# A change to a kernel

A Trainium2 kernel in raw Bass. Each change is traced through the code before it is run; then its result is given, and at the end why.

## The inputs

From the reference program:

~~~python
kernel_name = 'mk_perceiver_d1_seqx_r2_18a80c'
~~~

The reference program's inputs, by name, type and shape:

~~~text
x: float32 [4, 128, 512]
ctx_768: float32 [4, 2048, 384]
L0_xattn_Wq: float32 [512, 512]
L0_xattn_bq: float32 [512]
L0_xattn_Wk: float32 [384, 512]
L0_xattn_bk: float32 [512]
L0_xattn_Wv: float32 [384, 512]
L0_xattn_bv: float32 [512]
L0_attn_W_dq: float32 [512, 128]
L0_attn_W_uq: float32 [128, 512]
L0_attn_q_ln_g: float32 [128]
L0_attn_q_ln_b: float32 [128]
L0_attn_W_dkv: float32 [512, 128]
L0_attn_W_ukv: float32 [128, 1024]
L0_attn_kv_ln_g: float32 [128]
L0_attn_kv_ln_b: float32 [128]
L0_attn_W_o: float32 [512, 512]
L0_ffn_gate_w: float32 [16, 512]
L0_ffn_bias_e: float32 [16]
L0_ffn_up_w: float32 [16, 256, 512]
L0_ffn_down_w: float32 [16, 512, 256]
L0_ffn_shared_up: float32 [1024, 512]
L0_ffn_shared_down: float32 [512, 1024]
~~~

## The kernel

This version passes the check below. Parts that the changes do not touch are left out, as marked.

~~~python
from contextlib import ExitStack
import math
import numpy as np
import concourse.bass as bass
from concourse import mybir
P = 128
F32 = mybir.dt.float32
F32R = mybir.dt.float32r
U8 = mybir.dt.uint8
I32 = mybir.dt.int32
ALU = mybir.AluOpType
ACT = mybir.ActivationFunctionType
AX = mybir.AxisListType
SHARED_BLOCKS = 4
def layer_program(nc, x, ctx_in, ctxT_in, wqT, wkT, wv, wd, wu, woT, experts, bq, bk, bv, gate, bias_e,
                  gammas_betas, out):
    NB, S, D = x.shape
    NKEY, TD = ctx_in.shape[1:]
    DC = D // P
    TC = TD // P
    CHUNK = 512
    KT = CHUNK // P
    NCH = NKEY // CHUNK
    G = NB * NCH
    HEADS = 16
    DH = D // HEADS
    ROWS = P // DH
    HT = HEADS // ROWS
    NX = experts.shape[0]
    NE = gate.shape[2]
    NSH = NX - NE
    IC = 2
    HALF = DC * IC * P
    T = NB * S
    GROUPS, PER, TOP_GROUPS, TOP_K, ROUTED_SCALE = 4, 4, 2, 4, 2.5
    EPS = 1e-5
    SLOT = P // 2
    NQ = P // SLOT
    MORE = T // SLOT - 1
    NS = (T * TOP_K + NE * (SLOT - 1)) // SLOT
    NG = -(-NS // NQ)
    GS = NE // NQ
    ND = NQ * (NG - GS)
    NK = TOP_K * NB
    XSCALE = float(D) ** -0.5
    HSCALE = float(DH) ** -0.5
    RING, RING_T = 3, 4
    NW = 5
    W_V, W_D, W_O = range(2, NW)
    TDB = TD + 2
    assert S == P and HALF == IC * D and NE == GROUPS * PER and wd.shape[2] == 2 * P
    assert NB == 4 and HT == 4 and ROWS == 4 and NCH == KT == 4 and NSH == SHARED_BLOCKS
    with ExitStack() as es:
        def sb(name, shape, dt=F32):
            return es.enter_context(nc.sbuf_tensor(name, shape, dt))
        def at(name, shape, offset, dt=F32):
            return nc.alloc_sbuf_tensor_at(name, shape, dt, offset=offset)
        def f32(ap):
            return ap.bitcast(F32)
        def sem(name):
            return es.enter_context(nc.semaphore(name))
# ... lines 62 to 65 left out
        earlier = sb("earlier", [P, NE, NE])
# ... lines 67 to 88 left out
        raw_at = -(-nc.sbuf_base // 32) * 32
# ... lines 90 to 124 left out
        RING_B, S_B, QK_B, WV_B, CT_B, W_B = ((RING + RING_T) * KT * TD * 4, 2 * NKEY * 4, 2 * TC * T * 4, 2 * TC * D * 4,
                                              4 * TC * CHUNK * 4, 4 * HALF * 4)
        EXPERT_B = 2 * HALF * 4
# ... lines 128 to 136 left out
        def wx_place(e):
            return wx_at + e * EXPERT_B
# ... lines 139 to 148 left out
        UW = at("UW", [P, 4 * HALF], uw_at, F32R)
        DW = at("DW", [P, 4 * HALF], dw_at, F32R)
# ... lines 151 to 162 left out
        def hwT(u):
            even = hwT_first if u < NB * ROWS // 2 else hwT_last
            return (even, hwT_odd)[u % 2][:, u % ROWS // 2, :]
        def aT(b, i):
            return (aT_first if b < NB // 2 else aT_last)[:, i, :]
# ... lines 168 to 176 left out
        def u_part(e, i):
            return u_w[e][i] if e < 2 else uw2[e - 2][:, i, :]
        def d_part(e, i):
            return d_w[e][i] if e < 2 else dw2[e - 2][:, i, :]
        def inner(first, second, e, m):
            return (first if e < 2 else second)[:, e % 2, m, :]
        WX = at("WX", [P, NE * 2 * HALF], wx_at)
        NXS, NYS = 4, 3
# ... lines 185 to 194 left out
        NL = NYS
# ... lines 196 to 200 left out
        B_END = (0, 5, 6, 3)
# ... lines 202 to 209 left out
        after = [qk_at + QK_B]
        def small(name, shape, dt=F32):
            o = after[0]
            after[0] += -(-math.prod(shape[1:]) // 8) * 32
            assert after[0] <= wx_place(8)
            return at(name, shape, o, dt)
        r_exp = small("r_exp", [P, NB, NE])
        r_sel = small("r_sel", [P, NB, NE])
        r_pos = small("r_pos", [P, NB, NE])
        r_is = small("r_is", [P, TOP_K, NB * NE])
        r_one, r_sco, r_sc, r_msk, r_rank = (small(f"r_{n}", [P, NB, NE]) for n in ("one", "sco", "sc", "msk", "rank"))
        r_w, r_cw = r_one, r_sc
        r_gs, r_gr, r_gm = (small(f"r_{n}", [P, NB, GROUPS]) for n in ("gs", "gr", "gm"))
        r_sum = small("r_sum", [P, NB])
        r_nt, r_base, r_end, r_from, r_back = (small(f"r_{n}", [P, NE]) for n in ("nt", "base", "end", "from", "back"))
        pos4, row4, group4, cw4 = (small(n, [P, NK]) for n in ("pos4", "row4", "group4", "cw4"))
        pos_int, row_int = (small(n, [P, NK], I32) for n in ("pos_int", "row_int"))
        r_c1 = at("r_c1", [P, NB, NE, NE], raw_at)
        r_c2 = at("r_c2", [P, NB, NE, NE], raw_at + 4096)
        r_g1 = at("r_g1", [P, NB, GROUPS, GROUPS], raw_at)
        r_g2 = at("r_g2", [P, NB, GROUPS, GROUPS], raw_at + 256)
        r_pair = at("r_pair", [P, NB * GROUPS, 6], raw_at + 512)
        s_exp = at("s_exp", [P, ND], raw_at + 4096)
        s_ent, s_free = (at(n, [P, NG], raw_at + 4352 + 128 * i) for i, n in enumerate(("s_ent", "s_free")))
        s_int = at("s_int", [P, NG], raw_at + 4608, I32)
        in_row = at("in_row", [P, NK, P], uw_at)
        in_group = at("in_group", [P, NK, 2 * NG], uw_at + 8192)
        r_eq = at("r_eq", [P, NK, NG], uw_at + 8192 + 3072)
        r_at = at("r_at", [P, TOP_K, NB * NE], uw_at + 8192 + 3072 + 1536)
        r_more = at("r_more", [P, NE, MORE], uw_at + 8192 + 3072 + 1536 + 1024)
        r_ended = at("r_ended", [P, ND, NE], uw_at + 8192 + 3072 + 1536 + 1024 + 512)
        x_rows = nc.dram_tensor("x_rows", (T, D), F32, kind="Internal").ap()
        y_rows = nc.dram_tensor("y_rows", (T * TOP_K + NG * P, D), F32, kind="Internal").ap()
        bank = [es.enter_context(nc.psum_tensor(f"bank{i}", [P, 512], F32)) for i in range(8)]
# ... lines 244 to 253 left out
        LO_V, LO_D, LO_O = 1, 2, 3
# ... lines 255 to 265 left out
        lg_mm, rexp_ok, sel_ok, cnt_mm, cnt_ok, ent_ok, ent_mm, idx_ok = (sem(n) for n in (
            "lg_mm", "rexp_ok", "sel_ok", "cnt_mm", "cnt_ok", "ent_ok", "ent_mm", "idx_ok"))
        up_mm, relu_ok, sq_ok, g_ok, acc_mm, base_ok, y_out = (sem(n) for n in (
            "up_mm", "relu_ok", "sq_ok", "g_ok", "acc_mm", "base_ok", "y_out"))
# ... lines 270 to 281 left out
        dve_link, pool_link = sem("dve_link"), sem("pool_link")
        IN_SLOT = (2, 1)
        NSMALL = 5
        def tok(b):
            return slice(b * S, (b + 1) * S)
        LAG = 5
        POST = NCH - 1 + LAG + 1
        U_STEP = POST + 4
        UNITS = NB * ROWS
        WO_STEP = U_STEP + ROWS - 1 + 3
        STEPS = WO_STEP + NCH * (NB - 1) + 3
        B_S, B_W, B_O, B_POST, B_A = 2, 3, 4, 5, 7
        B_ACC, B_UP = (1, B_O, B_A, B_S), ((B_POST, 0), (6, B_W))
        def rows_bank(b):
            return 1 if b < NB // 2 else B_S
        FIRST = 2
        HT_TOK = T // 2
        UP_SPLIT, DOWN_SPLIT = (25, 26), (28, 30)
        UP_STEP = ((26, 27), (28, 28))
        DOWN_STEP = ((30, 31), (31, 32))
        B_XT, B_H, B_HT, B_Y = (0, B_POST), (6, B_W), (1, B_O), (B_A, B_S)
        def half_bank(e, h):
            return B_UP[e][0] if h else B_POST
        def half(h):
            return slice(h * HT_TOK, (h + 1) * HT_TOK)
        def s_bank(g):
            return (B_S, 1)[g % 2]
        def hs_bank(u):
            return 0 if u % 2 else 6
        def batch_at(step, first):
            b, r = divmod(step - first, NCH)
            return b if r == 0 and 0 <= b < NB else None
        def unit_at(step, lag):
            u = step - U_STEP - lag
            return u if 0 <= u < UNITS else None
# ... lines 317 to 321 left out
        def _(sp):
# ... lines 323 to 329 left out
            def load_chunk(g):
                b, c = divmod(g, NCH)
                if g >= RING:
                    sp.wait_ge(o_mm, g - RING + 1)
                src = ctx_in[b, c * CHUNK:(c + 1) * CHUNK, :].rearrange("(p k) t -> p k t", k=KT)
                sp.dma_start(ring[:, g % RING], src).then_inc(ctx_at[g % RING], 16)
            def load_chunk_T(g):
                if g >= RING_T:
                    sp.wait_ge(cTlo_ok, TC * (g - RING_T + 1))
                sp.dma_start(ring_T[:, g % RING_T], ctxT_in[g].rearrange("p (t n) -> p t n", t=TC)).then_inc(ctxT_at[g % RING_T], 16)
            def load_item(n, src, cols):
                sp.dma_start(raw[:, n % 2, 0:cols], src.rearrange("p c n -> p (c n)")).then_inc(raw_in[n % 2], 16)
# ... lines 342 to 364 left out
            def load_expert(e):
                n = 2 * HALF if e < NSH - 1 else HALF
                sp.dma_start(raw[:, e % 2, 0:n], experts[e, :, 0:n]).then_inc(raw_in[e % 2], 16)
            sp.wait_ge(w_lo, LO_O)
            load_expert(0)
            load_expert(1)
            def load_routed(e):
                o = e * 2 * HALF
                sp.dma_start(WX[:, o:o + 2 * HALF], experts[NSH + e]).then_inc(wx_in[e // NQ], 16)
            sp.wait_ge(o_mm, G)
            for e in (0, 1, 2):
                load_routed(e)
            for e in range(FIRST):
                sp.wait_ge(u_lo, e + 1)
                sp.wait_ge(d_lo, e + 1)
                load_expert(e + FIRST)
            sp.wait_ge(wo_mm, NB)
            load_routed(10)
            load_routed(11)
            sp.wait_ge(up_mm, IC * FIRST + IC)
            load_routed(3)
            sp.wait_ge(up_mm, IC * NSH)
            load_routed(8)
            sp.wait_ge(acc_mm, FIRST)
            load_routed(4)
            load_routed(5)
            sp.wait_ge(ent_mm, 1)
            load_routed(12)
            sp.wait_ge(idx_ok, 1)
            load_routed(7)
            sp.wait_ge(acc_mm, FIRST + 1)
            load_routed(6)
            for e in (9, 13, 14, 15):
                load_routed(e)
            sp.wait_ge(up_copied, NG - GS)
            sp.dma_start(d3_w[:].rearrange("p m d -> p (m d)"), experts[NSH - 1, :, HALF:2 * HALF]).then_inc(d3_in, 16)
            sp.wait_ge(zeros_out, 16 * NL)
            for i in range(NYS):
                sp.wait_ge(ys_out[i], 16 * len(range(i, NG - NL, NYS)))
            for b in range(NB):
                y = y_rows[b * P * TOP_K:(b + 1) * P * TOP_K, :].rearrange("(p k) d -> p k d", k=TOP_K)
                for i in range(2):
# ... lines 407 to 412 left out
        def _(pool):
            nc.gpsimd.memset(ident[:], 0.0).then_inc(pool_link, 1)
            nc.gpsimd.memset(upper[:], 0.0).then_inc(pool_link, 1)
            nc.gpsimd.memset(earlier[:], 1.0).then_inc(pool_link, 1)
            nc.gpsimd.memset(lowest[:], -3.4e38).then_inc(consts, 1)
            nc.gpsimd.memset(mhalf[:], -0.5).then_inc(consts, 1)
# ... lines 419 to 426 left out
            pool.wait_ge(consts, 5)
            def numbers_of(dst, pattern, base=0, by_partition=0):
                return nc.gpsimd.iota(dst[:], pattern, base=base, channel_multiplier=by_partition, allow_small_or_imprecise_dtypes=True)
            numbers_of(slot_no, [[1, ND]])
# ... lines 431 to 433 left out
            def inverse_root(n):
                pool.wait_ge(var_ok, n + 1)
                nc.gpsimd.tensor_tensor(rstd[:, n:n + 1], var[:, n:n + 1], mhalf[:, 0:1], ALU.pow).then_inc(rstd_ok, 1)
# ... lines 437 to 441 left out
            for step in range(1, STEPS):
# ... lines 443 to 447 left out
                if (u := unit_at(step, 1)) is not None:
# ... lines 449 to 451 left out
                    rd = hrd[:, b, r * HT:(r + 1) * HT].unsqueeze(2).to_broadcast([P, HT, P])
                    nc.gpsimd.tensor_tensor(w3, w3, rd, ALU.mult).then_inc(hw_ok, 1)
                if (b := batch_at(step, WO_STEP)) is not None:
                    n = norm_no["last", b]
# ... lines 456 to 466 left out
            def gather_rows(s):
                if s >= NXS:
                    pool.wait_ge(xsT_mm, s - NXS + 1)
                nc.gpsimd.indirect_dma_start(
                    out=xs[:, s % NXS, :], out_offset=None, in_=x_rows,
                    in_offset=bass.IndirectOffsetOnAxis(ap=from_row[:, s:s + 1], axis=0),
                ).then_inc(xs_in[s % NXS], 16)
            def scatter_rows(s):
                pool.wait_ge(ys_ok, s + 1)
                nc.gpsimd.indirect_dma_start(
                    out=y_rows, out_offset=bass.IndirectOffsetOnAxis(ap=to_row[:, s:s + 1], axis=0),
                    in_=ys[:, s % NYS, :], in_offset=None,
                ).then_inc(ys_out[s % NYS], 16)
            for b in range(NB):
                pool.wait_ge(rows_out[b], 16)
            pool.wait_ge(idx_ok, 1)
            pool.wait_ge(u_lo_pool, 1)
            for s in range(NXS):
# ... lines 485 to 500 left out
        def _(act_e):
            copy = nc.scalar.copy
            def item_hi(n, dst, cols):
                act_e.wait_ge(raw_in[n % 2], 16 * (n // 2))
                copy(dst, raw[:, n % 2, 0:cols]).then_inc(w_hi, 1)
            def up_hi(e):
                act_e.wait_ge(raw_in[e % 2], (e // 2 + IN_SLOT[e % 2] + 1) * 16)
                copy(u_part(e, 0), raw[:, e % 2, 0:HALF]).then_inc(u_hi, 1)
            def down_hi(e):
                copy(d_part(e, 0), raw[:, e % 2, HALF:2 * HALF]).then_inc(d_hi, 1)
            def rows_hi(n, b, src):
                act_e.wait_ge(xT_mm, n + 1)
                copy(xT_h[:, :, tok(b)], src[:, :].rearrange("p (c t) -> p c t", c=DC)).then_inc(xhi_ok, 1)
            def chunk_hi(g, t):
                if t == 0:
                    act_e.wait_ge(ctxT_at[g % RING_T], 16 * (g // RING_T + 1))
                if g >= 2 and t == 0:
                    act_e.wait_ge(s_mm, g - 1)
                copy(cT[:, g % 2, 0, t, :], ring_T[:, g % RING_T, t, :]).then_inc(cThi_ok, 1)
            def squares(e):
                for m in range(IC):
                    a = act[:, e % 2, m, :]
                    act_e.wait_ge(up_mm, IC * e + m + 1)
                    act_e.wait_ge(g_ok, FIRST + e % 2 + 1)
                    nc.scalar.activation(a, bank[B_UP[e % 2][m]][:], ACT.Relu).then_inc(relu_ok, 1)
                    act_e.wait_ge(relu_ok, IC * e + m + 1)
                    if e == NSH - 1:
                        nc.scalar.activation(act3[:, m, :], a, ACT.Square).then_inc(sq_ok, 1)
                    else:
                        nc.scalar.activation(inner(gh, gh2, e, m), a, ACT.Square)
                        nc.scalar.activation(a, a, ACT.Square).then_inc(sq_ok, 1)
            def squares_half(e, h):
                k = FIRST * h + e + 1
                a = act[:, e, :, half(h)]
                act_e.wait_ge(up_mm, k)
                nc.scalar.activation(a, bank[half_bank(e, h)][:].rearrange("p (m t) -> p m t", m=IC), ACT.Relu).then_inc(relu_ok, 1)
                act_e.wait_ge(relu_ok, k)
                nc.scalar.activation(gh[:, e, :, half(h)], a, ACT.Square)
                nc.scalar.activation(a, a, ACT.Square).then_inc(sq_ok, 1)
            def query_key_hi(h):
                act_e.wait_ge(wqk_in[h], 32)
                copy(wq_h[:, h * D:(h + 1) * D], raw[:, 0, h * D:(h + 1) * D]).then_inc(wq_hi, 1)
                copy(wk2[:, 0, h, 0:TD], raw[:, 1, h * TD:(h + 1) * TD]).then_inc(wk_hi, 1)
# ... lines 544 to 560 left out
            def chunk_weights(b, c):
                act_e.wait_ge(xnb_ok, b + 1)
                w = sc[:, b % 2, c * CHUNK:(c + 1) * CHUNK]
                nc.scalar.activation(w, w, ACT.Exp, bias=xnb[:, b:b + 1], scale=XSCALE,
                                     accum_out=xden[:, NCH * b + c:NCH * b + c + 1]).then_inc(w_ok, 1)
# ... lines 566 to 651 left out
            def group_hidden(g):
                act_e.wait_ge(hs_up, g + 1)
                if g >= 2:
                    act_e.wait_ge(hsT_mm, g - 1)
                nc.scalar.activation(hs[:, g % 2, :], bank[B_H[g % 2]][:, 0:IC * P], ACT.Relu).then_inc(hs_ok, 1)
            def group_hidden_T(g):
                act_e.wait_ge(hsT_mm, g + 1)
                if g >= 2:
                    act_e.wait_ge(ys_mm, g - 1)
                nc.scalar.activation(hsT[:, g % 2, :], bank[B_HT[g % 2]][:, 0:IC * P], ACT.Square).then_inc(hsT_ok, 1)
            def group_results(g):
                act_e.wait_ge(ys_mm, g + 1)
                if g >= NYS:
                    act_e.wait_ge(ys_out[g % NYS], 16 * (g // NYS))
                y = ys if g < NG - NL else ys_h
                nc.scalar.activation(y[:, g % NYS, :], bank[B_Y[g % 2]][:], ACT.Identity,
                                     scale=s_cw[:, g:g + 1]).then_inc(ys_ok, 1)
            act_e.wait_ge(idx_ok, 1)
            for g in range(NG + 2):
                if g < NG:
# ... lines 672 to 677 left out
        def _(dve):
            V_ = nc.vector
            links = [0]
            def link(ins):
                links[0] += 1
                ins.then_inc(dve_link, 1)
                dve.wait_ge(dve_link, links[0])
            def item_lo(n, hi, lo, cols):
                dve.wait_ge(w_hi, n - W_V + 1)
                V_.tensor_tensor(lo, raw[:, n % 2, 0:cols], f32(hi), ALU.subtract).then_inc(w_lo, 1)
            def up_lo(e):
                dve.wait_ge(u_hi, e + 1)
                V_.tensor_tensor(u_part(e, 1), raw[:, e % 2, 0:HALF], f32(u_part(e, 0)), ALU.subtract).then_inc(u_lo, 1)
            def down_lo(e):
                dve.wait_ge(d_hi, e + 1)
                V_.tensor_tensor(d_part(e, 1), raw[:, e % 2, HALF:2 * HALF], f32(d_part(e, 0)), ALU.subtract).then_inc(d_lo, 1)
            def moments(n, b):
                link(V_.bn_stats(stats[:, n, :], res[:, b, :]))
                link(V_.bn_aggr(mv[:, n, :], stats[:, n, :]))
                V_.tensor_scalar(var[:, n:n + 1], mv[:, n, 1:2], EPS, None, ALU.add).then_inc(var_ok, 1)
            def normalise(n, b):
                if n >= 2:
                    dve.wait_ge(xT_mm, n - 1)
                    kind, before = order[n - 2 - NB][1:] if n - 2 >= NB else ("first", 0)
                    if kind == "last":
                        dve.wait_ge(rows_out[before], 16)
                dve.wait_ge(rstd_ok, n + 1)
                V_.tensor_scalar(xn[:, n % 2, :], res[:, b, :], mv[:, n, 0:1], rstd[:, n:n + 1],
                                 ALU.subtract, ALU.mult).then_inc(xn_ok, 1)
            def rows_lo(n, b, src):
                dve.wait_ge(xhi_ok, n + 1)
                V_.tensor_tensor(xT_l[:, :, tok(b)], src[:, :].rearrange("p (c t) -> p c t", c=DC),
                                 f32(xT_h[:, :, tok(b)]), ALU.subtract).then_inc(xlo_ok, 1)
            def mask_and_max(u, between=lambda: None):
                b, r = divmod(u, ROWS)
                s3 = bank[hs_bank(u)][:].rearrange("p (j k) -> p j k", j=HT)
                dve.wait_ge(hs_mm, u + 1)
                link(V_.scalar_tensor_tensor(out=masked[:].rearrange("p (j k) -> p j k", j=HT), in0=s3, scalar=0.0,
                                             in1=upper[:].unsqueeze(1).to_broadcast([P, HT, P]), op0=ALU.is_equal, op1=ALU.max))
                link(V_.copy_predicated(bank[hs_bank(u)][:], masked[:], lowest[:, 0:1].to_broadcast([P, HT * P])))
                between()
                V_.tensor_reduce(out=hnb[:, b, r * HT:(r + 1) * HT], in_=s3, op=ALU.max, axis=AX.X,
                                 negate=True).then_inc(hnb_ok, 1)
            def inverse_sums(u):
                b, r = divmod(u, ROWS)
                dve.wait_ge(exp_ok, u + 1)
                V_.reciprocal(hrd[:, b, r * HT:(r + 1) * HT], hden[:, b, r * HT:(r + 1) * HT]).then_inc(hrd_ok, 1)
            def gated(e):
                for m in range(IC):
                    dve.wait_ge(sq_ok, IC * e + m + 1)
                    V_.tensor_tensor(inner(gl, gl2, e, m), act[:, e % 2, m, :], f32(inner(gh, gh2, e, m)), ALU.subtract).then_inc(g_ok, 1)
            def gated_half(e, h):
                dve.wait_ge(sq_ok, FIRST * h + e + 1)
                V_.tensor_tensor(gl[:, e, :, half(h)], act[:, e, :, half(h)], f32(gh[:, e, :, half(h)]), ALU.subtract).then_inc(g_ok, 1)
            def flat(t):
                return t[:].rearrange("p b e -> p (b e)")
            def ranks(dst, c1, c2, v, n):
                mine = v[:].unsqueeze(3).to_broadcast([P, NB, n, n])
                other = v[:].unsqueeze(2).to_broadcast([P, NB, n, n])
                V_.tensor_tensor(c1[:], other, mine, ALU.is_gt)
                link(V_.tensor_tensor(c2[:], other, mine, ALU.is_equal))
                link(V_.tensor_tensor(c2[:], c2[:], earlier[:, 0:n, 0:n].unsqueeze(1).to_broadcast([P, NB, n, n]), ALU.mult))
                link(V_.tensor_tensor(c1[:], c1[:], c2[:], ALU.add))
                link(V_.tensor_reduce(out=dst[:], in_=c1[:], op=ALU.add, axis=AX.X))
            def routing(between):
                dve.wait_ge(rexp_ok, NB)
                link(V_.tensor_scalar(flat(r_one), flat(r_exp), 1.0, None, ALU.add))
                link(V_.reciprocal(flat(r_sco), flat(r_one)))
                link(V_.tensor_tensor(r_sc[:], r_sco[:], bias_s[:].unsqueeze(1).to_broadcast([P, NB, NE]), ALU.add))
                v = r_sc[:].rearrange("p b (g e) -> p (b g) e", g=GROUPS)
                V_.tensor_tensor(r_pair[:, :, 0:3], v[:, :, 0:3], v[:, :, 1:4], ALU.add)
                V_.tensor_tensor(r_pair[:, :, 3:5], v[:, :, 0:2], v[:, :, 2:4], ALU.add)
                link(V_.tensor_tensor(r_pair[:, :, 5:6], v[:, :, 0:1], v[:, :, 3:4], ALU.add))
                link(V_.tensor_reduce(out=flat(r_gs), in_=r_pair[:], op=ALU.max, axis=AX.X))
                ranks(r_gr, r_g1, r_g2, r_gs, GROUPS)
                link(V_.tensor_scalar(flat(r_gm), flat(r_gr), float(TOP_GROUPS), None, ALU.is_lt))
                link(V_.tensor_tensor(r_msk[:].rearrange("p b (g e) -> p (b g) e", g=GROUPS), v,
                                      flat(r_gm).unsqueeze(2).to_broadcast([P, NB * GROUPS, PER]), ALU.mult))
                between()
                ranks(r_rank, r_c1, r_c2, r_msk, NE)
                V_.tensor_scalar(flat(r_sel), flat(r_rank), float(TOP_K), None, ALU.is_lt).then_inc(sel_ok, 1)
                dve.wait_ge(sel_ok, 1)
            def weights():
                link(V_.tensor_tensor(flat(r_w), flat(r_sel), flat(r_sco), ALU.mult))
                link(V_.tensor_reduce(out=r_sum[:], in_=r_w[:], op=ALU.add, axis=AX.X))
                link(V_.tensor_scalar(r_sum[:], r_sum[:], 1e-20, None, ALU.add))
                link(V_.reciprocal(r_sum[:], r_sum[:]))
                V_.scalar_tensor_tensor(out=r_cw[:], in0=r_w[:], scalar=ROUTED_SCALE, in1=r_sum[:].unsqueeze(2).to_broadcast([P, NB, NE]),
                                        op0=ALU.mult, op1=ALU.mult)
                link(V_.tensor_tensor(r_is[:], flat(r_rank).unsqueeze(1).to_broadcast([P, TOP_K, NB * NE]),
                                      place_no[:].unsqueeze(2).to_broadcast([P, TOP_K, NB * NE]), ALU.is_equal))
                by_place(cw4, r_cw)
            def by_place(dst, values):
                link(V_.tensor_tensor(r_at[:], r_is[:], flat(values).unsqueeze(1).to_broadcast([P, TOP_K, NB * NE]), ALU.mult))
                link(V_.tensor_reduce(out=dst[:], in_=r_at[:].rearrange("p k (b e) -> p (k b) e", b=NB), op=ALU.add, axis=AX.X))
            def rows_of_groups():
                counts = bank[B_A][:, NB * NE:NB * NE + NE]
                dve.wait_ge(cnt_mm, 1)
                dve.wait_ge(numbers, 2)
                link(V_.tensor_tensor(r_more[:], counts.unsqueeze(2).to_broadcast([P, NE, MORE]),
                                      filled[:].unsqueeze(1).to_broadcast([P, NE, MORE]), ALU.is_gt))
                link(V_.tensor_reduce(out=r_nt[:], in_=r_more[:], op=ALU.add, axis=AX.X))
                link(V_.tensor_tensor(r_c1[:, 0], r_nt[:].unsqueeze(1).to_broadcast([P, NE, NE]), earlier[:], ALU.mult))
                link(V_.tensor_reduce(out=r_base[:], in_=r_c1[:, 0], op=ALU.add, axis=AX.X))
                link(V_.tensor_scalar(r_from[:], r_base[:], float(NE - 1), float(SLOT), ALU.add, ALU.mult))
                V_.tensor_tensor(r_back[:], own_row[:], r_from[:], ALU.subtract)
                number = bank[B_A][:, 0:NB * NE].rearrange("p (b e) -> p b e", b=NB)
                link(V_.tensor_tensor(r_pos[:], r_from[:].unsqueeze(1).to_broadcast([P, NB, NE]), number, ALU.add))
                own = r_msk[:]
                link(V_.scalar_tensor_tensor(out=own, in0=number, scalar=float(SLOT), in1=r_back[:].unsqueeze(1).to_broadcast([P, NB, NE]),
                                             op0=ALU.is_lt, op1=ALU.mult))
                V_.tensor_tensor(r_pos[:], r_pos[:], own, ALU.add).then_inc(cnt_ok, 1)
                dve.wait_ge(cnt_ok, 1)
                by_place(pos4, r_pos)
                link(V_.tensor_copy(pos_int[:], pos4[:]))
                link(V_.tensor_scalar(row_int[:], pos_int[:], P - 1, None, ALU.bitwise_and))
                link(V_.tensor_copy(row4[:], row_int[:]))
                link(V_.tensor_tensor(group4[:], pos4[:], row4[:], ALU.subtract))
                V_.tensor_tensor(in_row[:], row_no[:].unsqueeze(1).to_broadcast([P, NK, P]),
                                 row4[:].unsqueeze(2).to_broadcast([P, NK, P]), ALU.is_equal)
                link(V_.tensor_tensor(r_eq[:], group_row[:].unsqueeze(1).to_broadcast([P, NK, NG]),
                                      group4[:].unsqueeze(2).to_broadcast([P, NK, NG]), ALU.is_equal))
                V_.tensor_tensor(in_group[:, :, 0:NG], r_eq[:], entry_no[:].rearrange("p k b -> p (k b)").unsqueeze(2).to_broadcast([P, NK, NG]), ALU.mult)
                V_.tensor_tensor(in_group[:, :, NG:2 * NG], r_eq[:], cw4[:].unsqueeze(2).to_broadcast([P, NK, NG]),
                                 ALU.mult).then_inc(ent_ok, 1)
            def slot_experts():
                link(V_.tensor_tensor(r_end[:], r_base[:], r_nt[:], ALU.add))
                link(V_.tensor_tensor(r_ended[:], slot_no[:].unsqueeze(2).to_broadcast([P, ND, NE]),
                                      r_end[:].unsqueeze(1).to_broadcast([P, ND, NE]), ALU.is_ge))
                link(V_.tensor_reduce(out=s_exp[:], in_=r_ended[:], op=ALU.add, axis=AX.X))
                link(V_.tensor_scalar(slot_expert[:], s_exp[:], float(NE - 1), None, ALU.min))
            def group_entries():
                dve.wait_ge(ent_mm, 1)
                V_.tensor_copy(s_cw[:], bank[B_POST][:, NG:2 * NG])
                link(V_.tensor_copy(s_ent[:], bank[B_POST][:, 0:NG]))
                V_.tensor_scalar(s_int[:], s_ent[:], 1.0, 0.0, ALU.subtract, ALU.max)
                link(V_.scalar_tensor_tensor(out=s_free[:], in0=s_ent[:], scalar=0.0, in1=spare_row[:], op0=ALU.is_equal, op1=ALU.mult))
                V_.tensor_scalar(s_token[:], s_ent[:, NG - NL:NG], 0.0, -float(T), ALU.is_equal, ALU.mult)
                V_.tensor_scalar(from_row[:], s_int[:], 2, None, ALU.logical_shift_right)
                V_.scalar_tensor_tensor(out=to_row[:], in0=s_ent[:], scalar=1.0, in1=s_free[:],
                                        op0=ALU.subtract, op1=ALU.add).then_inc(idx_ok, 1)
                dve.wait_ge(idx_ok, 1)
                link(V_.tensor_copy(s_row[:], from_row[:, NG - NL:NG]))
                link(V_.tensor_tensor(s_token[:], s_token[:], s_row[:], ALU.add))
            def query_lo(h):
                dve.wait_ge(wq_hi, h + 1)
                V_.tensor_tensor(wq_l[:, h * D:(h + 1) * D], raw[:, 0, h * D:(h + 1) * D], f32(wq_h[:, h * D:(h + 1) * D]),
                                 ALU.subtract).then_inc(wq_lo_ok, 1)
            def first_moments(b):
                dve.wait_ge(x_in[b], 16)
                moments(b, b)
# ... lines 829 to 851 left out
            def chunk_lo(g, t):
                dve.wait_ge(cThi_ok, TC * g + t + 1)
                V_.tensor_tensor(cT[:, g % 2, 1, t, :], ring_T[:, g % RING_T, t, :], f32(cT[:, g % 2, 0, t, :]),
                                 ALU.subtract).then_inc(cTlo_ok, 1)
# ... lines 856 to 864 left out
            def small_parts():
                dve.wait_ge(small_in, 16 * NSMALL)
                link(V_.tensor_copy(gate_h[:], gate_s[:]))
                V_.tensor_tensor(gate_l[:], gate_s[:], f32(gate_h[:]), ALU.subtract).then_inc(small_ok, 1)
                V_.tensor_tensor(res[:], res[:], bv_s[:].unsqueeze(1).to_broadcast([P, NB, D]), ALU.add).then_inc(bv_ok, 1)
            def query_constants():
                dve.wait_ge(c_mm, 1)
                link(V_.tensor_reduce(out=ccol[:], in_=bank[3][:, 0:2 * NB].rearrange("p (b i) -> p b i", b=NB), op=ALU.add, axis=AX.X))
                V_.tensor_scalar(ccol[:], ccol[:], bias4[:, TC:TC + 1], None, ALU.add).then_inc(c_ok, 1)
                dve.wait_ge(c_ok, 1)
            for step in range(1, STEPS):
# ... lines 876 to 915 left out
                if 0 <= g < G:
# ... lines 917 to 922 left out
                    if c == NCH - 1:
                        dve.wait_ge(s_ok, g + 1)
                        link(V_.reduce_max(xm[:, b:b + 1], xmax[:, NCH * b:NCH * (b + 1)], AX.X))
                        V_.tensor_scalar(xnb[:, b:b + 1], xm[:, b:b + 1], -XSCALE, None, ALU.mult).then_inc(xnb_ok, 1)
                if U_STEP <= step < G:
                    chunk_lo(step, 2)
# ... lines 929 to 948 left out
                if (b := batch_at(step, POST - 1)) is not None:
# ... lines 950 to 953 left out
                    if b >= 1:
                        dve.wait_ge(oT_mm, b)
                    V_.tensor_scalar(onorm[:], bank[B_O][:, 0:TD], xrd[:, b:b + 1], None, ALU.mult).then_inc(o_ok, 1)
                if (b := batch_at(step, WO_STEP)) is not None:
                    dve.wait_ge(wo_mm, b + 1)
# ... lines 959 to 963 left out
                if unit_at(step, 0) == UNITS - 1:
                    inverse_sums(UNITS - 1)
                for e in range(FIRST):
                    if step == UP_STEP[e][1] + 2:
                        gated_half(e, 0)
                    if step == UP_SPLIT[e]:
                        up_lo(e)
                    if step == DOWN_SPLIT[e]:
                        down_lo(e)
            routing(lambda: gated_half(0, 1))
            gated_half(1, 1)
            weights()
            gated(FIRST)
            rows_of_groups()
            slot_experts()
            group_entries()
            def group_rows(g):
                dve.wait_ge(xsT_mm, g + 1)
                if g >= 2:
                    dve.wait_ge(hs_up, g - 1)
                V_.tensor_copy(xsT[:, g % 2, :], bank[B_XT[g % 2]][:]).then_inc(xsT_ok, 1)
            def named(g):
                d = NQ * (g - GS)
                _, values = nc.values_load_multi_w_load_instructions(
                    slot_expert[0:1, d:d + NQ], engines=[mybir.EngineType.DVE], min_val=0, max_val=NE - 1)
                return values
            def copy_up(g, expert):
                if g == GS:
                    dve.wait_ge(up_mm, IC * NSH)
                    for i in range(GS):
                        dve.wait_ge(wx_in[i], 16 * NQ)
                if g >= GS + 2:
                    dve.wait_ge(hs_up, g - 1)
                for q in range(NQ):
                    last = V_.tensor_copy(up_copy[g % 2][:, q, :], WX[:, bass.ds(expert[q] * (2 * HALF), HALF)])
                last.then_inc(up_copied, 1)
            def copy_down(g, expert):
                if g == GS:
                    dve.wait_ge(acc_mm, NSH - 1)
                if g >= GS + 2:
                    dve.wait_ge(ys_mm, g - 1)
                for q in range(NQ):
                    last = V_.tensor_copy(down_copy[g % 2][:, q, :], WX[:, bass.ds(expert[q] * (2 * HALF) + HALF, HALF)])
                last.then_inc(down_copied, 1)
# ... lines 1008 to 1011 left out
            def tokens_of(g):
                i = g - (NG - NL)
                dve.wait_ge(xsT_mm, NG - NXS + i + 1)
                V_.tensor_scalar(of_token[:, i, :], token_no[:], s_token[:, i:i + 1], None, ALU.is_equal).then_inc(token_ok, 1)
            def results_lo(g):
                i = g - (NG - NL)
                dve.wait_ge(ys_ok, g + 1)
                V_.scalar_tensor_tensor(out=ys_l[i][:], in0=bank[B_Y[g % 2]][:], scalar=s_cw[:, g:g + 1],
                                        in1=f32(ys_h[:, g % NYS, :]), op0=ALU.mult, op1=ALU.subtract).then_inc(ylo_ok, 1)
            for g in range(NG + 1):
                if g - 1 >= GS:
# ... lines 1023 to 1031 left out
            def add_rows(b):
                for i in range(2):
                    dve.wait_ge((yr_in, yr_second)[i][b], 16)
                    for k in range(2):
                        link(V_.tensor_tensor(res[:, b, :], res[:, b, :], yr[b][i][:, k, :], ALU.add))
            def add_last(b):
                dve.wait_ge(end_mm, b + 1)
                V_.tensor_tensor(res[:, b, :], res[:, b, :], bank[B_END[b]][:], ALU.add).then_inc(y_ok[b], 1)
# ... lines 1040 to 1045 left out
        def _(pe):
            mm = nc.tensor.matmul
            def split_mm(dst, a, b, start, stop):
                mm(dst, a[0], b[1], start=start, stop=False)
                mm(dst, a[0], b[0], start=False, stop=False)
                return mm(dst, a[1], b[0], start=False, stop=stop)
            def rows_T(n, dst):
                pe.wait_ge(xn_ok, n + 1)
                for c in range(DC):
                    last = nc.tensor.transpose(dst[:, c * P:(c + 1) * P], xn[:, n % 2, c * P:(c + 1) * P], ident[:])
                last.then_inc(xT_mm, 1)
            pe.wait_ge(consts, 5)
            def queries_to_keys(h):
                pe.wait_ge(wq_lo_ok, h + 1)
                pe.wait_ge(wk_lo_ok, h + 1)
                if h == 0:
                    pe.wait_ge(bk_ok, 1)
                for d in range(DC):
                    o = h * D + d * P
                    last = split_mm(bank[d][:, 0:TDB], (wq_h[:, o:o + P], wq_l[:, o:o + P]), (wk2[:, 0, h, :], wk2[:, 1, h, :]),
                                    h == 0, h == DC - 1)
                    if h == DC - 1:
                        last.then_inc(m_mm, 1)
# ... lines 1069 to 1078 left out
            for c in range(DC):
# ... lines 1080 to 1085 left out
                if c == 0:
                    pe.wait_ge(row_ok, 1)
                    pe.wait_ge(mlo_ok, DC)
                    for t in range(TC):
                        mm(bank[3][:, 2 * NB + t:2 * NB + t + 1], row_s[:, t * P:(t + 1) * P], ones[0:2, 0:1], start=True, stop=True)
                    mm(bank[3][:, 2 * NB + TC:2 * NB + TC + 1], row_s[:, TD:TD + 1].to_broadcast([2, P]), ones[0:2, 0:1],
                       start=True, stop=True).then_inc(bias_mm, 1)
            def query_constants():
                for b in range(NB):
                    for c in range(DC):
                        mm(bank[3][:, 2 * b:2 * b + 2], xT_h[:, c, tok(b)], M2[:, :, c, TD], start=c == 0, stop=False)
                        last = mm(bank[3][:, 2 * b:2 * b + 2], xT_l[:, c, tok(b)], M2[:, :, c, TD], start=False, stop=c == DC - 1)
                last.then_inc(c_mm, 1)
            def up(e):
                pe.wait_ge(u_lo, min(e + 1, NSH - 1))
                if e == NSH - 1:
                    pe.wait_ge(u_lo_pool, 1)
                for m in range(IC):
                    for c in range(DC):
                        o = c * IC * P + m * P
                        last = split_mm(bank[B_UP[e % 2][m]][:], (u_part(e, 0)[:, o:o + P], u_part(e, 1)[:, o:o + P]),
                                        (xT_h[:, c, :], xT_l[:, c, :]), c == 0, c == DC - 1)
                    last.then_inc(up_mm, 1)
            def down_tile(e, b, first=False, final=False):
                for m in range(IC):
                    o = m * D
                    last = split_mm(bank[B_ACC[b]][:], (inner(gh, gh2, e, m)[:, tok(b)], inner(gl, gl2, e, m)[:, tok(b)]),
                                    (d_part(e, 0)[:, o:o + D], d_part(e, 1)[:, o:o + D]), first and m == 0, final and m == IC - 1)
                return last
            def down(e, final=False):
                pe.wait_ge(d_lo, e + 1)
                pe.wait_ge(g_ok, IC * (e + 1))
                for b in range(NB):
                    last = down_tile(e, b, final=final)
                last.then_inc(acc_mm, 1)
            def up_half(e, h, m):
                pe.wait_ge(u_lo, e + 1)
                for c in range(DC):
                    o = c * IC * P + m * P
                    last = split_mm(bank[half_bank(e, h)][:, m * HT_TOK:(m + 1) * HT_TOK],
                                    (u_w[e][0][:, o:o + P], u_w[e][1][:, o:o + P]),
                                    (xT_h[:, c, half(h)], xT_l[:, c, half(h)]), c == 0, c == DC - 1)
                if m == IC - 1:
                    last.then_inc(up_mm, 1)
            def first_experts(step):
                for e in range(FIRST):
# ... lines 1132 to 1146 left out
            def pair_scores(u):
                b, r = divmod(u, ROWS)
                pe.wait_ge(qkv_ok, 3 * b + 2)
                if u >= 2:
                    pe.wait_ge(exp_ok, u)
                for j in range(HT):
                    for i in range(2):
                        rows = slice((r + i) * DH, (r + i + 1) * DH)
                        o = slice(j * P, (j + 1) * P)
                        last = mm(bank[hs_bank(u + i)][:, o], qk_s[rows, 0, o], qk_s[rows, 1, o], start=True, stop=True)
                last.then_inc(hs_mm, 2)
            def unit_T(u, step):
                pe.wait_ge(hw_ok, u + 1)
                if step - LAG < G:
                    pe.wait_ge(wT_ok, step - LAG + 1)
                elif u >= 1:
                    pe.wait_ge(hwT_ok, u)
                for j in range(HT):
                    last = nc.tensor.transpose(bank[B_W][:, j * P:(j + 1) * P], hw[:, u % 2, j * P:(j + 1) * P], ident[:])
                last.then_inc(hwT_mm, 1)
# ... lines 1167 to 1295 left out
            for e in range(FIRST):
                pe.wait_ge(relu_ok, FIRST)
                for m in range(IC):
                    up_half(e, 1, m)
            pe.wait_ge(rexp_ok, NB)
            def down_half(e):
                pe.wait_ge(g_ok, FIRST + e + 1)
                for b in (2, 3):
                    last = down_tile(e, b, first=e == 0)
                last.then_inc(acc_mm, 1)
            def counts():
                pe.wait_ge(sel_ok, 1)
                pe.wait_ge(alo_ok, NB)
                sel = r_sel[:].rearrange("p b e -> p (b e)")
                mm(bank[B_A][:, 0:NB * NE], upper[:], sel, start=True, stop=False)
                for j in range(1, NB):
                    mm(bank[B_A][:, j * NE:NB * NE], ones[:, 0:1].to_broadcast([P, P]), sel[:, 0:(NB - j) * NE], start=False, stop=j == NB - 1)
                for b in range(NB):
                    last = mm(bank[B_A][:, NB * NE:(NB + 1) * NE], ones[:, 0:1].to_broadcast([P, P]), sel[:, b * NE:(b + 1) * NE], start=b == 0, stop=b == NB - 1)
                last.then_inc(cnt_mm, 1)
            def entries():
                pe.wait_ge(ent_ok, 1)
                pe.wait_ge(relu_ok, IC * FIRST + 1)
                for q in range(NK):
                    last = mm(bank[B_POST][:, 0:2 * NG], in_row[:, q, :], in_group[:, q, :], start=q == 0, stop=q == NK - 1)
                last.then_inc(ent_mm, 1)
            pe.wait_ge(relu_ok, FIRST + 1)
            up(2)
            counts()
            pe.wait_ge(relu_ok, FIRST + 2)
            up(3)
            pe.wait_ge(cnt_ok, 1)
            down_half(0)
            down_half(1)
            entries()
            down(2, final=True)
            def group_rows_T(g):
                pe.wait_ge(xs_in[g % NXS], 16 * (g // NXS + 1))
                if g == 0:
                    pe.wait_ge(relu_ok, IC * FIRST + 2)
                elif g == 1:
                    pe.wait_ge(idx_ok, 1)
                else:
                    pe.wait_ge(xsT_ok, g - 1)
                for c in range(DC):
                    last = nc.tensor.transpose(bank[B_XT[g % 2]][:, c * P:(c + 1) * P], xs[:, g % NXS, c * P:(c + 1) * P], ident[:])
                last.then_inc(xsT_mm, 1)
# ... lines 1343 to 1359 left out
            def group_hidden_T(g):
                pe.wait_ge(hs_ok, g + 1)
                if g < 2:
                    pe.wait_ge(base_ok, NB)
                else:
                    pe.wait_ge(hsT_ok, g - 1)
                for m in range(IC):
                    last = nc.tensor.transpose(bank[B_HT[g % 2]][:, m * P:(m + 1) * P], hs[:, g % 2, m * P:(m + 1) * P], ident[:])
                last.then_inc(hsT_mm, 1)
# ... lines 1369 to 1395 left out
            pe.wait_ge(d3_in, 16)
            pe.wait_ge(sq_ok, FIRST * 2 + IC * (NSH - FIRST))
            pe.wait_ge(token_ok, NL)
            for b in range(NB):
# ... lines 1400 to 1406 left out
def kernel(**inputs):
# ... lines 1408 to 1410 left out
    D = a["x"].shape[2]
    def rows(w):
        return w.reshape(-1, P, w.shape[1]).transpose(1, 0, 2)
# ... lines 1414 to 1445 left out
    aps = [nc.dram_tensor(f"in_{k}", v.shape, mybir.dt.from_np(v.dtype), kind="ExternalInput").ap() for k, v in arrays.items()]
    out = nc.dram_tensor("out_y", a["x"].shape, F32, kind="ExternalOutput").ap()
# ... lines 1448 to 1451 left out
~~~

## The check

Each version is built for the chip and then run in the instruction-level simulator with its race detector on. The run must end, and the outputs must be finite and agree with the reference within bounds. A version can fail by a data race, a semaphore race, a deadlock, NaN or inf, wrong values, a read of memory that it has not written, or a refusal by the build. The simulator fills memory that was never written with NaN and refuses most reads of bytes that still belong to an earlier tile.

## Change 1, to the kernel above

~~~diff
--- before.py
+++ after.py
@@ -224,11 +224,10 @@
         r_nt, r_base, r_end, r_from, r_back = (small(f"r_{n}", [P, NE]) for n in ("nt", "base", "end", "from", "back"))
         pos4, row4, group4, cw4 = (small(n, [P, NK]) for n in ("pos4", "row4", "group4", "cw4"))
         pos_int, row_int = (small(n, [P, NK], I32) for n in ("pos_int", "row_int"))
-        r_c1 = at("r_c1", [P, NB, NE, NE], raw_at)
-        r_c2 = at("r_c2", [P, NB, NE, NE], raw_at + 4096)
-        r_g1 = at("r_g1", [P, NB, GROUPS, GROUPS], raw_at)
-        r_g2 = at("r_g2", [P, NB, GROUPS, GROUPS], raw_at + 256)
-        r_pair = at("r_pair", [P, NB * GROUPS, 6], raw_at + 512)
+        r_c = at("r_c", [P, NB * NE * (NE + 1)], raw_at)
+        r_g = at("r_g", [P, NB * GROUPS * (GROUPS + 1)], raw_at + 5120)
+        r_pair = at("r_pair", [P, NB * GROUPS, 6], raw_at + 5632)
+        r_before = at("r_before", [P, NE, NE], raw_at)
         s_exp = at("s_exp", [P, ND], raw_at + 4096)
         s_ent, s_free = (at(n, [P, NG], raw_at + 4352 + 128 * i) for i, n in enumerate(("s_ent", "s_free")))
         s_int = at("s_int", [P, NG], raw_at + 4608, I32)
@@ -372,7 +371,7 @@
                 o = e * 2 * HALF
                 sp.dma_start(WX[:, o:o + 2 * HALF], experts[NSH + e]).then_inc(wx_in[e // NQ], 16)
             sp.wait_ge(o_mm, G)
-            for e in (0, 1, 2):
+            for e in (0, 1, 2, 9):
                 load_routed(e)
             for e in range(FIRST):
                 sp.wait_ge(u_lo, e + 1)
@@ -385,16 +384,14 @@
             load_routed(3)
             sp.wait_ge(up_mm, IC * NSH)
             load_routed(8)
+            sp.wait_ge(idx_ok, 1)
+            for e in (7, 12, 13):
+                load_routed(e)
             sp.wait_ge(acc_mm, FIRST)
             load_routed(4)
             load_routed(5)
-            sp.wait_ge(ent_mm, 1)
-            load_routed(12)
-            sp.wait_ge(idx_ok, 1)
-            load_routed(7)
             sp.wait_ge(acc_mm, FIRST + 1)
-            load_routed(6)
-            for e in (9, 13, 14, 15):
+            for e in (6, 14, 15):
                 load_routed(e)
             sp.wait_ge(up_copied, NG - GS)
             sp.dma_start(d3_w[:].rearrange("p m d -> p (m d)"), experts[NSH - 1, :, HALF:2 * HALF]).then_inc(d3_in, 16)
@@ -731,15 +728,23 @@
                 V_.tensor_tensor(gl[:, e, :, half(h)], act[:, e, :, half(h)], f32(gh[:, e, :, half(h)]), ALU.subtract).then_inc(g_ok, 1)
             def flat(t):
                 return t[:].rearrange("p b e -> p (b e)")
-            def ranks(dst, c1, c2, v, n):
-                mine = v[:].unsqueeze(3).to_broadcast([P, NB, n, n])
-                other = v[:].unsqueeze(2).to_broadcast([P, NB, n, n])
-                V_.tensor_tensor(c1[:], other, mine, ALU.is_gt)
-                link(V_.tensor_tensor(c2[:], other, mine, ALU.is_equal))
-                link(V_.tensor_tensor(c2[:], c2[:], earlier[:, 0:n, 0:n].unsqueeze(1).to_broadcast([P, NB, n, n]), ALU.mult))
-                link(V_.tensor_tensor(c1[:], c1[:], c2[:], ALU.add))
-                link(V_.tensor_reduce(out=dst[:], in_=c1[:], op=ALU.add, axis=AX.X))
-            def routing(between):
+            def ranks(dst, c, v, n):
+                h = n // 2
+                while h:
+                    pairs = c[:].rearrange("p (m x) -> p m x", x=2 * h * (n + 1))
+                    first, second = (pairs[:, :, o:o + h * n].rearrange("p m (i j) -> p m i j", j=n)[:, :, :, 0:h] for o in (h, h * n))
+                    v_first, v_second = (flat(v).rearrange("p (m k h) -> p m k h", k=2, h=h)[:, :, k, :] for k in range(2))
+                    shape = [P, NB * n // (2 * h), h, h]
+                    V_.tensor_tensor(first, v_second.unsqueeze(2).to_broadcast(shape), v_first.unsqueeze(3).to_broadcast(shape), ALU.is_gt)
+                    last = V_.tensor_tensor(second, v_first.unsqueeze(2).to_broadcast(shape), v_second.unsqueeze(3).to_broadcast(shape), ALU.is_ge)
+                    h //= 2
+                link(last)
+                all_pairs = c[:].rearrange("p (b x) -> p b x", b=NB)[:, :, 0:n * n].rearrange("p b (i j) -> p b i j", j=n)
+                link(V_.tensor_reduce(out=dst[:], in_=all_pairs, op=ALU.add, axis=AX.X))
+            def routing():
+                for c, n in ((r_g, GROUPS), (r_c, NE)):
+                    own = c[:].rearrange("p (m x) -> p m x", x=n + 1)[:, :, 0]
+                    V_.memset(own, 0.0)
                 dve.wait_ge(rexp_ok, NB)
                 link(V_.tensor_scalar(flat(r_one), flat(r_exp), 1.0, None, ALU.add))
                 link(V_.reciprocal(flat(r_sco), flat(r_one)))
@@ -749,15 +754,15 @@
                 V_.tensor_tensor(r_pair[:, :, 3:5], v[:, :, 0:2], v[:, :, 2:4], ALU.add)
                 link(V_.tensor_tensor(r_pair[:, :, 5:6], v[:, :, 0:1], v[:, :, 3:4], ALU.add))
                 link(V_.tensor_reduce(out=flat(r_gs), in_=r_pair[:], op=ALU.max, axis=AX.X))
-                ranks(r_gr, r_g1, r_g2, r_gs, GROUPS)
+                ranks(r_gr, r_g, r_gs, GROUPS)
                 link(V_.tensor_scalar(flat(r_gm), flat(r_gr), float(TOP_GROUPS), None, ALU.is_lt))
                 link(V_.tensor_tensor(r_msk[:].rearrange("p b (g e) -> p (b g) e", g=GROUPS), v,
                                       flat(r_gm).unsqueeze(2).to_broadcast([P, NB * GROUPS, PER]), ALU.mult))
-                between()
-                ranks(r_rank, r_c1, r_c2, r_msk, NE)
+                ranks(r_rank, r_c, r_msk, NE)
                 V_.tensor_scalar(flat(r_sel), flat(r_rank), float(TOP_K), None, ALU.is_lt).then_inc(sel_ok, 1)
                 dve.wait_ge(sel_ok, 1)
             def weights():
+                dve.wait_ge(up_mm, 2 * FIRST)
                 link(V_.tensor_tensor(flat(r_w), flat(r_sel), flat(r_sco), ALU.mult))
                 link(V_.tensor_reduce(out=r_sum[:], in_=r_w[:], op=ALU.add, axis=AX.X))
                 link(V_.tensor_scalar(r_sum[:], r_sum[:], 1e-20, None, ALU.add))
@@ -777,8 +782,8 @@
                 link(V_.tensor_tensor(r_more[:], counts.unsqueeze(2).to_broadcast([P, NE, MORE]),
                                       filled[:].unsqueeze(1).to_broadcast([P, NE, MORE]), ALU.is_gt))
                 link(V_.tensor_reduce(out=r_nt[:], in_=r_more[:], op=ALU.add, axis=AX.X))
-                link(V_.tensor_tensor(r_c1[:, 0], r_nt[:].unsqueeze(1).to_broadcast([P, NE, NE]), earlier[:], ALU.mult))
-                link(V_.tensor_reduce(out=r_base[:], in_=r_c1[:, 0], op=ALU.add, axis=AX.X))
+                link(V_.tensor_tensor(r_before[:], r_nt[:].unsqueeze(1).to_broadcast([P, NE, NE]), earlier[:], ALU.mult))
+                link(V_.tensor_reduce(out=r_base[:], in_=r_before[:], op=ALU.add, axis=AX.X))
                 link(V_.tensor_scalar(r_from[:], r_base[:], float(NE - 1), float(SLOT), ALU.add, ALU.mult))
                 V_.tensor_tensor(r_back[:], own_row[:], r_from[:], ALU.subtract)
                 number = bank[B_A][:, 0:NB * NE].rearrange("p (b e) -> p b e", b=NB)
@@ -970,11 +975,12 @@
                         up_lo(e)
                     if step == DOWN_SPLIT[e]:
                         down_lo(e)
-            routing(lambda: gated_half(0, 1))
+            routing()
+            gated_half(0, 1)
+            weights()
+            rows_of_groups()
             gated_half(1, 1)
-            weights()
             gated(FIRST)
-            rows_of_groups()
             slot_experts()
             group_entries()
             def group_rows(g):
@@ -1096,7 +1102,7 @@
                         mm(bank[3][:, 2 * b:2 * b + 2], xT_h[:, c, tok(b)], M2[:, :, c, TD], start=c == 0, stop=False)
                         last = mm(bank[3][:, 2 * b:2 * b + 2], xT_l[:, c, tok(b)], M2[:, :, c, TD], start=False, stop=c == DC - 1)
                 last.then_inc(c_mm, 1)
-            def up(e):
+            def up(e, between=None):
                 pe.wait_ge(u_lo, min(e + 1, NSH - 1))
                 if e == NSH - 1:
                     pe.wait_ge(u_lo_pool, 1)
@@ -1105,6 +1111,8 @@
                         o = c * IC * P + m * P
                         last = split_mm(bank[B_UP[e % 2][m]][:], (u_part(e, 0)[:, o:o + P], u_part(e, 1)[:, o:o + P]),
                                         (xT_h[:, c, :], xT_l[:, c, :]), c == 0, c == DC - 1)
+                        if between is not None and m == 0 and c == 1:
+                            between()
                     last.then_inc(up_mm, 1)
             def down_tile(e, b, first=False, final=False):
                 for m in range(IC):
@@ -1320,14 +1328,13 @@
                     last = mm(bank[B_POST][:, 0:2 * NG], in_row[:, q, :], in_group[:, q, :], start=q == 0, stop=q == NK - 1)
                 last.then_inc(ent_mm, 1)
             pe.wait_ge(relu_ok, FIRST + 1)
-            up(2)
-            counts()
+            up(2, counts)
             pe.wait_ge(relu_ok, FIRST + 2)
             up(3)
             pe.wait_ge(cnt_ok, 1)
+            entries()
             down_half(0)
             down_half(1)
-            entries()
             down(2, final=True)
             def group_rows_T(g):
                 pe.wait_ge(xs_in[g % NXS], 16 * (g // NXS + 1))
~~~

### Trace

1. The hunks, in order.
 - `r_c1`, `r_c2`, `r_g1`, `r_g2` become `r_c`, `r_g` and `r_before`; `r_pair` moves to `raw_at + 5632`.
 - SP loads expert 9 after `o_mm`; 7, 12 and 13 after `idx_ok`, ahead of the `acc_mm` wait; 6, 14 and 15 come last.
 - `ranks` writes a pair table; `routing` clears diagonals with `memset` and loses `between`.
 - `weights` waits for `up_mm` 4.
 - `rows_of_groups` uses `r_before`.
 - DVE order becomes routing, gated_half(0,1), weights, rows_of_groups, gated_half(1,1), gated(2).
 - PE `up(2, counts)` runs counts inside the accumulation; `entries` runs ahead of `down_half`.

2. Sizes. D = 512 (DH = 32), HALF = 1024. `r_c` is 4·16·17·4 = 4352 bytes, `r_g` 4·4·5·4 = 320 at 5120, `r_pair` 384 at 5632, ending at 6016. The old tables ended at 8192, so the footprint shrinks. `s_exp` at 4096..4224 overlaps the tail of `r_c`, but DVE writes it after the linked reduce of `r_c`. NS = 3056//64 = 47, NG = 24, ND = 32; `s_ent`, `s_free` and `s_int` start at or beyond 4352. `r_before` reuses bytes of a finished `r_c`. No live overlap here.

3. Does `ranks` cover each matrix element once? Take n = 16. For h = 8, x = 2·8·17 = 272 and m = 4, one block per batch. `first` starts at 8: rows 0..7, columns 8..15. `second` starts at 128: rows 8..15, columns 0..7. For h = 4, x = 136 and m = 8: block 1 starts at 136 = 8·16 + 8, on the diagonal. For h = 1, x = 34 and m = 32; block 7 starts at 238 = 14·17, block 8 at 272, the second batch. The last slice needs h·n + h·n = 32 ≤ 34. For n = 4, h = 2 gives x = 20, m = 4; h = 1 gives 10, 8. Every off-diagonal element is written once, and `own` at stride n+1 writes the diagonals. `all_pairs` takes 256 of every 272, or 16 of every 20. No element stays unwritten.

4. Are the comparisons right? In `first`, `v_second.unsqueeze(2)` varies over j and `v_first.unsqueeze(3)` over i, giving v[j] > v[i] for j later. In `second`, v[j] >= v[i] for j earlier, which counts ties toward the lower index. The old rule was greater, plus equal times `earlier`. If `earlier` holds 1 for j < i, as its name and its use in `r_base` indicate, the ranks agree. Operands keep three free dimensions, as the old `[P, NB, n, n]` did, and both inputs are in SBUF with 128 partitions starting together.

5. Links inside `ranks`. Only the last comparison is linked. The Trainium skill's page on the PSUM buffer calls the VectorE queue strict FIFO, while its VectorE page warns that a same-engine read after write needs a semaphore. The link is on the last writer, and the earlier writers of `c` precede it in that FIFO; `r_pair` already uses that form with unlinked writes before one link. The `memset`s lie several links earlier. `r_gs` and `r_msk` are linked before use. This closes.

6. The `memset`s now precede `dve.wait_ge(rexp_ok, NB)`. Could `raw` still be read there? If `raw` starts at `raw_at`, which the names suggest, slot 0 last holds expert 2: `load_expert(2)` follows `u_lo` 1 and `d_lo` 1, and `down_lo(0)` runs at step 28. Its readers are `up_hi(2)`, `down_hi(2)` and their low parts. `up(2)` needs `u_lo` 3 and `down(2)` needs `d_lo` 3. The printed step calls cover e < 2; the calls for expert 2 are in left-out lines. If they are DVE's own, each waits for `u_hi` or `d_hi`, so ACT has read. The `rexp_ok` guard no longer covers this write. The printed lines show no definite overlap; it remains the principal uncertainty.

7. `weights` writes `r_at` at `uw_at` + 12800, inside `UW`, which from its size holds the four parts of experts 0 and 1. PE reads them in `up_half`. Formerly gated_half(1,1), by way of `sq_ok`, came first. Increments of `up_mm`: two for the first halves, two for the second halves, so `dve.wait_ge(up_mm, 2 * FIRST)` = 4 means `up_half(1, 1, 1)` finished, and MATMULs complete in program order. `in_row`, `in_group` and `r_more` follow. The added wait replaces the lost order.

8. Deadlock? PE: `relu_ok` 3, then up(2) to c = 1, then counts needs `sel_ok`. DVE reaches `sel_ok` needing only `rexp_ok` 4, which PE itself has awaited. gated_half(0,1) needs `sq_ok` 3. DVE then waits for `cnt_mm`, given inside up(2). ACT squares(2) needs `g_ok` 3, already given before `weights`. Squares_half(1,1) needs `up_mm` 4, so PE's `relu_ok` 4 arrives. up(3) finishes; `cnt_ok` comes from DVE. entries needs `ent_ok` (rows_of_groups) and `relu_ok` 5 (squares(2), m = 0). Then `g_ok` 4 lets squares(3) and down_half(1) go; gated(2) makes 6 for down(2). group_entries waits for `ent_mm`, which precedes nothing it blocks. No cycle, and the `g_ok` order is unchanged.

9. PSUM. up(2) m = 0 accumulates in bank 5; counts starts groups in bank 7 only, so `has_written` of bank 5 is not cleared. In bank 7 the second start comes after the first group is complete. down_half writes banks 7 and 2 after `cnt_ok`, when DVE has read the counts. entries writes bank 5 after `relu_ok` 5, when ACT has read it. The next writer of bank 5, group_rows_T(1), waits for `idx_ok`, after the DVE reads. No bank conflict.

10. `idx_ok` no longer implies `down_half`. Printed users include Pool gathers into `xs`, ACT group work and SP loads. ACT and DVE group work follows PE transposes, which queue behind down(2). The placement of `xs` is left out.

11. SP loads. `small` asserts an end at or below `wx_place(8)`; by `idx_ok`, slot_experts and by_place have read those tables, so 7 is free of them. `UW` spans 16384 bytes, two slots of 8192, which fits 12 and 13: entries read `in_row` and `in_group` before `ent_mm`, and `r_ended` was read before `idx_ok`. Expert 9 now needs only `o_mm` 16 in place of `acc_mm` 3. The addresses are left out, so neither its old owner nor the alignment of `uw_at` can be shown. Counts on `wx_in[e // 2]` still reach 32 each, and DVE waits for the full value; no partial count is used.

12. Forecast. Values, order, banks and waits all trace clean; the `UW` reuse, the riskiest printed access, is closed by `dve.wait_ge(up_mm, 2 * FIRST)`. What could still fail is a data race through hidden placement: expert 9, or the early diagonal clears. Nothing printed makes it happen, so a pass is the likelier result.

Verdict before the run: it passes the check (chance of passing: 76 in 100).

### Result

The version passed the check. It also gave the right result on a Trainium2 chip.

## Why change 1 passed

A near version failed with a data race:

~~~text
RaceCondition: Single-core race (core 0)
WRITE(r_at_150) without proper synchronization with prior op READ(UW_61) which is PE instruction #987, but this WRITE is only synchronized with PE instructions through #972.
Prior Instruction I-4546 :  PE Matmult out=[dt.float32@bank6_set+256:[[512, 128], [1, 256]]] in=[dt.float32r@xT_h_set+256:[[2048, 128], [1, 256]], dt.float32r@UW_61_set+3200:[[4096, 128], [1, 128]]] start_tensor_calc=False stop_tensor_calc=False tile_size=(128, 128) tile_position=(0, 0) 
[cut]
~~~

From that version to this one:

~~~diff
--- before.py
+++ after.py
@@ -763,4 +763,5 @@
                 dve.wait_ge(sel_ok, 1)
             def weights():
+                dve.wait_ge(up_mm, 2 * FIRST)
                 link(V_.tensor_tensor(flat(r_w), flat(r_sel), flat(r_sco), ALU.mult))
                 link(V_.tensor_reduce(out=r_sum[:], in_=r_w[:], op=ALU.add, axis=AX.X))
~~~

Moving `weights()` ahead of `gated_half(1, 1)` was the weakest place. `by_place` writes `r_at` at `uw_at + 8192 + 3072 + 1536`, that is, 12800 bytes into `UW`, while PE may still read expert weights there. The message's `UW_61_set+3200` is the same address, 3200 × 4 = 12800. Its operands (bank6 at 256, `xT_h` from 256) are those of `up_half(1, 1, 1)` at c = 0.

Before the change, `gated_half(1, 1)` stood first: its `sq_ok` 4 follows `squares_half(1, 1)`, which waits for `up_mm` 4. In the new order only `gated_half(0, 1)` precedes, reaching `up_mm` 3. The message agrees: synchronized through #972, reader #987. Fifteen matmuls further is 12 for m = 0 of expert 1, then three in c = 0 of m = 1.

`dve.wait_ge(up_mm, 2 * FIRST)` closes it. `up_mm` rises once per expert and half, so 4 marks the last matmul of `up_half(1, 1, 1)`. The code gives the count, the message the pair, and the Trainium skill's TensorE page says matmuls complete in program order. The wait cannot hang: PE issues those halves before counts, and their waits do not depend on `weights`.

The trace in hindsight. Step 7 decided it, naming `r_at`, byte 12800, the lost `sq_ok` order and the value 4; the near run confirms that hazard. Steps 6, 10 and 11 rested on left-out placements: where `raw` begins, whose bytes `xs` covers, and who held expert 9's bytes. Step 7's reading of `UW` as four weight parts was inferred from its size; the message confirms an expert 1 weight read there. The pass shows no reported race from the early `memset` writes or the earlier load of 9. The correct chip run shows a right result there, not the absence of every race.

To carry over. When a reorder moves a write into reused weight bytes ahead of a step that used to wait on those weights' last reader, count which semaphore value the new order still guarantees, and check that an added wait reaches that last matmul.
